# A change to a kernel

A Trainium2 kernel in raw Bass. Each change is traced through the code before it is run; then its result is given, and at the end why.

## The inputs

From the reference program:

~~~python
kernel_name = 'mk_audio_tower_d1_tok_audfeat512_r4_6a5901'
~~~

The reference program's inputs, by name, type and shape:

~~~text
x: float32 [64, 750, 32]
L0_tok_W: float32 [128, 512]
L0_tok_b: float32 [128]
L0_attn_w_qkv: float32 [1536, 128]
L0_attn_reattn_w: float32 [8, 8]
L0_attn_ln_g: float32 [8]
L0_attn_ln_b: float32 [8]
L0_attn_w_out: float32 [128, 512]
L0_attn_b_out: float32 [128]
L0_ffn_gate_w: float32 [8, 128]
L0_ffn_w1: float32 [8, 128, 128]
L0_ffn_b1: float32 [8, 128]
L0_ffn_w2: float32 [8, 128, 128]
L0_ffn_b2: float32 [8, 128]
L0_ffn_sw1: float32 [128, 128]
L0_ffn_sb1: float32 [128]
L0_ffn_sw2: float32 [128, 128]
L0_ffn_sb2: float32 [128]
~~~

## The kernel

This version passes the check below. Parts that the changes do not touch are left out, as marked.

~~~python
from contextlib import ExitStack
import numpy as np
import concourse.bass as bass
from concourse import mybir
F32 = mybir.dt.float32
F32R = mybir.dt.float32r
ALU = mybir.AluOpType
ACT = mybir.ActivationFunctionType
AX_X = mybir.AxisListType.X
B, T, C = 64, 750, 32
PATCH, STRIDE = 16, 8
D = 128
N = (T - PATCH) // STRIDE + 1
HEADS, DH = 8, 64
E = 8
SLOTS = 4
NG = B // SLOTS
W = SLOTS * N
NS = 96
# ... lines 20 to 22 left out
IC = 16
CHUNKS = 6
STARTS = [0, 15, 30, 46, 61, 76]
HALF = CHUNKS // 2
LN_EPS = 1e-5
N_ROUTE = 18
# ... lines 29 to 37 stand in the diff
        first += width
    return starts, first
# ... lines 40 to 44 left out
STEPS = [
    ("dots", 0), ("max", 0), ("mix", 0), ("sq", 0), "Z7", "Z6", ("exa", 0), ("av", 0), "Z2", ("ev", 0), "Z5",
    ("exb", 0), ("rstd", 0), ("inv", 0), ("scale", 0), "Z4", "Z3", ("dots", 1), ("max", 1), "XE", ("av", 1),
    ("mix", 1), "H2", ("ev", 1), "Z0", ("exa", 1), ("sq", 1), ("exb", 1), "XO", "OP", "H1", "shift", ("inv", 1),
# ... lines 49 to 58 stand in the diff
LAG.update({f"Z{e}": -2 for e in range(E + 1)})
LAG.update({f"H{k}": -2 for k in range(E // 2 + 1)})
LAG["XS"] = 1
NO_FILL = ("shift", "hold", "NH", "NH2", "R2", "R3", "XS", "H0", "H1", "H2", "H3", "H4")
FILLS = [step for step in STEPS if isinstance(step, str) and step not in NO_FILL]
EXPERTS = tuple(f"Z{e}" for e in range(E))
UNITS = ("H0", "H1", "H2", "H3", "H4")
NBANK = 3
BANK = {step: n % NBANK for n, step in enumerate(FILLS)}
LAYOUT = ("prepT", "prepB", "pA0", "pA1", "prepW", "prepX", "prepO", "pM", "pD", "prepE")
SPLIT_STEPS = ("prepT", "pA0", "pA1", "prepW", "prepO")
RAW_SPLITS = ("prepT", "prepW", "prepO")
FIRST, STEADY, END = -1, 2, NG - 2
# ... lines 72 to 79 left out
ORDER_0 = [
    ("dots", 0), "V3", ("max", 0), ("exa", 0), ("exb", 0), ("inv", 0), "XE", "XO", ("dots", 1), ("max", 1),
# ... lines 82 to 88 stand in the diff
    ("dots", 0), "Z8", ("max", 0), ("exa", 0), ("exb", 0), ("mix", 0), "Z7", "Z3", "Z4", ("dots", 1), ("max", 1),
    ("sq", 0), ("exa", 1), ("rstd", 0), ("av", 0), ("exb", 1), "Z1", "Z2", ("scale", 0), ("inv", 0), ("ev", 0), "Z6",
# ... lines 91 to 102 left out
def order(G):
    if isinstance(G, int) and G == 0:
        return ORDER_0
    if isinstance(G, int) and G >= LAST - len(ORDERS_END):
        return ORDERS_END[G - LAST]
    return STEPS
def first_hidden(G):
    return next((step for step in order(G) if step[0] == "Z"), None)
# ... lines 111 to 118 stand in the diff
def layout_banks():
    last_use = {bank: -1 for bank in range(NBANK)}
    chosen = {}
    for n, step in enumerate(SETUP):
        if step in BANK:
            last_use[BANK[step]] = n
        elif step in LAYOUT and not step.startswith("prep"):
# ... lines 126 to 130 left out
def fills_before(step, G, more=0):
    if step in LAYOUT or (isinstance(G, int) and G == FIRST):
# ... lines 133 to 145 left out
def audio_tower(nc, x, tables, tok_raw, qk_raw, wv_raw, wo_raw, w1_raw, w2_raw, weights_dram, out):
    with ExitStack() as ctx:
        def sb(name, shape, dt=F32):
            return ctx.enter_context(nc.sbuf_tensor(name, shape, dt))
        def split(name, shape):
            return sb(name + "_hi", shape, F32R), sb(name + "_lo", shape, F32R)
        def sem(name):
            return ctx.enter_context(nc.semaphore(name))
# ... lines 154 to 158 left out
        def column(name, rows=128):
            first, count = TABLE[name]
            return table[0:rows, first:first + count]
        ident = column("ident")
        vecT = column("vecT")
        diag16 = column("diag16")
        mixw = column("mixw")
# ... lines 166 to 175 stand in the diff
        mixc = sb("mixc", [128, HEADS])
        mixk = sb("mixk", [128, HEADS, IC])
        tokT = split("tokT", [128, KT, 128])
        woT_split = split("woT_split", [128, 4, 128])
        wvT = split("wvT", [128, 4, 128])
# ... lines 181 to 183 left out
        w1_split = split("w1_split", [128, E + 1, 128])
        gate_both = sb("gate_both", [128, 2 * E], F32R)
        gateT = gate_both[:, 0:E], gate_both[:, E:2 * E]
        b1_diag = sb("b1_diag", [128, E, 128])
        b1_neg = sb("b1_neg", [128, E])
        still = sb("still", [128, SLOTS])
        b2_all = sb("b2_all", [128, 128], F32R)
# ... lines 191 to 205 stand in the diff
        yT = sb("yT", [128, 2 * SLOTS, HALF, HEADS, IC])
        v_sb = sb("v_sb", [N, SLOTS, HEADS * DH])
        negmax = sb("negmax", [128, CHUNKS])
        sums = sb("sums", [128, 2, CHUNKS])
# ... lines 210 to 212 left out
        sq = sb("sq", [N, CHUNKS, HEADS, IC])
        sum4 = sb("sum4", [N, CHUNKS, 4, IC])
        sum2 = sb("sum2", [N, CHUNKS, 2, IC])
        sumsq = sb("sumsq", [N, CHUNKS, IC])
        lnvar = sb("lnvar", [N, CHUNKS, IC])
# ... lines 218 to 236 stand in the diff
        act1 = sb("act1", [128, E + 1, W])
        act1_split = split("act1_split", [128, E + 1, W])
        def blocks(buffer, first, count):
            flat = buffer.rearrange("p e w -> p (e w)")
            return flat[:, 128 * first:128 * (first + count)].rearrange("p (k m) -> p k m", m=128)
# ... lines 242 to 249 stand in the diff
        rest_loaded = sem("rest_loaded")
        tok_loaded = sem("tok_loaded")
# ... lines 252 to 258 left out
        stored = sem("stored")
# ... lines 260 to 273 left out
        oT_high = sem("oT_high")
# ... lines 275 to 287 left out
        rstd_ready = [sem(f"rstd_ready{k}") for k in range(2)]
        xsum_ready = sem("xsum_ready")
# ... lines 290 to 295 stand in the diff
        held = sem("held")
        weights_flat = sem("weights_flat")
# ... lines 298 to 304 left out
        def products(out, stationary, moving, start=True, stop=True):
            (s_hi, s_lo), (m_hi, m_lo) = stationary, moving
            nc.tensor.matmul(out, s_hi, m_hi, start=start, stop=False)
            nc.tensor.matmul(out, s_hi, m_lo, start=False, stop=False)
            return nc.tensor.matmul(out, s_lo, m_hi, start=False, stop=stop)
# ... lines 310 to 313 left out
        def wait_filled(eng, step, G=0):
            at_least(eng, filled[BANK[step]], fills_before(step, G, 1))
        def wait_emptied(eng, step, G=0):
            if step in LAYOUT or present(step, G):
                at_least(eng, emptied[BANK[step]], fills_before(step, G, 1))
        def wait_free(eng, step, G=0):
            at_least(eng, emptied[BANK[step]], fills_before(step, G))
        def wait_read(eng, G, earlier, step=None):
# ... lines 322 to 335 left out
        def chunked(ps):
            whole = ps[:, 0:W]
# ... lines 338 to 341 left out
        def values():
            return ps_av[:, 0:NS * HEADS // 2].rearrange("p (k n) -> p k n", n=NS)[:, :, 0:N]
# ... lines 344 to 353 left out
        def low_units(eng, step, G):
# ... lines 355 to 357 left out
            eng.wait_ge(units_high, len(UNITS) * (G + LAG[step]) + before + 1)
            hi, lo = [m[:, two, :] for m in act1_split]
            eng.tensor_tensor(lo, act1[:, two, :], hi.bitcast(F32), ALU.subtract).then_inc(units_ready, 1)
        def bank(step):
            return ps_fill[BANK[step]]
        def run(eng, do, prepare=None):
# ... lines 364 to 375 left out
                iteration(G)
            for step, G in TAIL:
# ... lines 378 to 384 stand in the diff
            def load(g):
                for rows in (slice(0, SPREAD_ROWS), slice(SPREAD_ROWS, NP2)):
                    sp.dma_start(xin[rows, :, :], x_pairs[rows, bass.ds(SLOTS * g, SLOTS), :]).then_inc(x_loaded, 16)
            sp.dma_start(table[:, 0:EARLY], tables[:, 0:EARLY]).then_inc(table_loaded, 16)
            load(0)
            sp.dma_start(tok_sb, tok_raw).then_inc(tok_loaded, 16)
            sp.dma_start(qkv[:, 0:8, :], qk_raw[:, 0:8, :]).then_inc(qkv_loaded, 16)
            sp.dma_start(wv_sb, wv_raw).then_inc(wv_loaded, 16)
            sp.dma_start(table[:, EARLY:], tables[:, EARLY:]).then_inc(rest_loaded, 16)
            sp.dma_start(wo_sb, wo_raw).then_inc(wo_loaded, 16)
            sp.dma_start(qkv[:, 8:12, :], qk_raw[:, 8:12, :]).then_inc(v_rows_loaded, 16)
            sp.dma_start(w1_sb, w1_raw).then_inc(experts_loaded, 16)
            sp.dma_start(w2_sb, w2_raw).then_inc(experts_loaded, 16)
            def do(step, G):
                if step == "XO" and exists(G + 2, NG):
                    wait_filled(sp, "XO", G)
                    load(G + 2)
                if step == "CT":
                    g = G + LAG[step]
                    sp.wait_ge(weights_flat, g + 1)
                    sp.dma_start(weights_dram, flat[:, :]).then_inc(weights_stored, 16)
                    sp.wait_ge(weights_stored, 16 * g + 16)
                    sp.dma_start(spread[:, :, :].rearrange("p e w -> p (e w)"),
                                 bass.AP(tensor=weights_dram.tensor, offset=0, ap=[[0, 128], [1, E * W]]))\
# ... lines 409 to 417 stand in the diff
        def _(pe):
            def fill(step, G=0):
                wait_free(pe, step, G)
                return bank(step)
            def transposes(step, G, pieces):
                for o, i, d in pieces:
                    last = pe.transpose(o, i, d)
                last.then_inc(filled[BANK[step]], 1)
            def prepare(step):
# ... lines 427 to 438 left out
                if step in ("pA0", "pA1"):
                    half = int(step[2])
                    rows = slice(DH * half, DH * half + DH)
                    for k in range(4):
                        last = pe.matmul(columns[k], qkv[rows, k, :], qkv[rows, 4 + k, :], start=True, stop=True)
                    last.then_inc(filled[BANK[step]], 1)
                elif step == "pD":
# ... lines 446 to 448 left out
                    last.then_inc(filled[BANK["pD"]], 1)
                else:
                    for k in range(4):
                        last = pe.matmul(ps[:, 0:128], qkv[:, 8 + k, :], woTb[:, k, :], start=(k == 0), stop=(k == 3))
                    last.then_inc(filled[BANK["pM"]], 1)
            def attention(kind, b, s):
                if kind == "dots":
                    g = G_of[0]
                    if s == 0:
                        wait_read(pe, g, [(f"Y{h}", 1) for h in range(HEADS)])
                        pe.wait_ge(xT_ready, g + 1)
# ... lines 460 to 469 stand in the diff
                        pe.wait_ge(mixk_ready, 1)
                    pe.wait_ge(probs_ready, b + 1)
# ... lines 472 to 487 left out
            def do(step, G):
                if isinstance(step, tuple):
# ... lines 490 to 497 stand in the diff
                if step in NO_FILL:
                    return
                g = G + LAG[step]
                if isinstance(G, int) and G == FIRST:
                    for weight in {"Y0": ["pA0", "pA1"], "BS": ["pM"]}.get(step, []):
                        wait_emptied(pe, weight)
                    if step in ("TK", "V0"):
                        pe.wait_ge(split_ready, nth({"TK": "prepT", "V0": "prepW"}[step], RAW_SPLITS))
# ... lines 506 to 519 left out
                operands = {
                    "TK": [("XE", 0), ("XO", 0)],
                    "TH": [("TK", 0)],
                    "TH2": [("OP", 0)],
                    "TX": [("TH", 0)],
                    "TX2": [("TH2", 0)],
                    "Y0": [("TX", 0)],
                    "V0": [("TX", 0)],
                    "RT": [("TX2", 0)],
                    first_hidden(G): [("TX2", 1)],
                    "YF": [("CT", 1)],
                    "OT": [("YF", 0)],
# ... lines 532 to 539 left out
                elif step == "TK":
                    for k in range(KT):
                        rows = [m[:, :, k // 2:k // 2 + N] for m in (xe, xo)[k % 2]]
# ... lines 543 to 561 stand in the diff
                elif step == "OP":
                    for k in range(4):
                        last = products(ps[:, 0:W], [w[:, k, :] for w in woT_split], [m[:, k, :, :] for m in oT],
# ... lines 565 to 581 stand in the diff
                    units = [unit for unit in order(G) if unit in UNITS]
                    for ahead, unit in enumerate(units):
                        pe.wait_ge(units_ready, len(UNITS) * g + ahead + 1)
                        k = int(unit[1])
                        for e in range(2 * k, min(2 * k + 2, E + 1)):
                            last = products(ps[:, 0:W], [w[:, e, :] for w in w2_split],
                                            [m[:, e, :] for m in act1_split], False,
# ... lines 589 to 596 stand in the diff
            def empty(step, G, dst, src, **kw):
                wait_filled(act, step, G)
                act.activation(dst, src, kw.pop("func", ACT.Copy), **kw).then_inc(emptied[BANK[step]], 1)
# ... lines 600 to 609 left out
            def square(b):
                act.wait_ge(mix_ready, b + 1)
                at_least(act, sumsq_ready, b)
                act.activation(sq[:, :, :, :].rearrange("p (a c) g i -> p a (c g i)", a=2),
                               ps_mix[0:N, :, 0:128 * HALF], ACT.Square).then_inc(sq_ready, 1)
# ... lines 615 to 624 left out
            def prepare(step):
                if step in SPLIT_STEPS:
                    hi, _, scale, value = weight_parts(step)
# ... lines 628 to 635 left out
                    act.activation(hi, value, ACT.Copy, scale=scale).then_inc(weight_high, 1)
            def do(step, G):
                if isinstance(step, tuple):
                    kind, s = step
                    b = SLOTS * G + s - BEHIND[kind]
                    if kind in ("exa", "exb"):
# ... lines 642 to 648 stand in the diff
                        attention_rstd(b)
                    return
                g = G + LAG[step]
                if step == "R2":
                    act.wait_ge(route, N_ROUTE * g + 2)
                    act.activation(exl[:, :, :], shift_l[:, :, :], ACT.Exp).then_inc(exl_ready, 1)
                if step[0] == "H":
# ... lines 656 to 663 left out
                    act.activation(act1_split[0][:, two, :], act1[:, two, :], ACT.Copy).then_inc(units_high, 1)
# ... lines 665 to 671 left out
                elif step == "TK":
                    at_least(act, shifted, G + 1)
                    empty(step, G, hT[:, :, :].rearrange("p s n -> p (s n)"), ps[:, 0:W], func=ACT.Identity,
# ... lines 675 to 684 stand in the diff
                    act.activation(combT[0:ROWS_CT, :], ps[0:ROWS_CT, 0:W], ACT.Copy).then_inc(high_ready[2], 1)
# ... lines 686 to 692 stand in the diff
                    act.activation(act1[:, E, :], ps[:, 0:W], ACT.Relu, bias=vecT[:, E:E + 1])\
# ... lines 694 to 700 stand in the diff
            def empty(step, G, dst, src):
                wait_filled(dve, step, G)
                dve.tensor_copy(dst, src).then_inc(emptied[BANK[step]], 1)
            dve.wait_ge(pool_consts, 1)
            dve.wait_ge(table_loaded, 16)
            steps = [0]
            def halves(hi, lo, value):
                dve.tensor_copy(hi, value).then_inc(halved, 1)
                steps[0] += 1
                dve.wait_ge(halved, steps[0])
                return dve.tensor_tensor(lo, value, hi.bitcast(F32), ALU.subtract)
            def prepare(step):
# ... lines 713 to 722 left out
                if step in SPLIT_STEPS:
                    hi, lo, scale, value = weight_parts(step)
# ... lines 725 to 727 left out
                    last.then_inc(split_ready if step in RAW_SPLITS else emptied[BANK[step]], 1)
                if step == "prepB":
                    dve.wait_ge(b1_cleared, 1)
                    dve.tensor_scalar(b1_neg[:, :], vecT[:, 0:E], -1.0, None, ALU.mult)
                    whole = b1_diag[:, :, :]
# ... lines 733 to 737 left out
                if step == "pM":
                    wait_filled(dve, "pM")
                    dve.tensor_copy(M[:, :], bank("pM")[:, 0:128]).then_inc(emptied[BANK["pM"]], 1)
                if step == "prepX":
                    dve.wait_ge(rest_loaded, 16)
                    dve.tensor_reduce(mixmean[:, 0:1], mixw, AX_X, ALU.add).then_inc(prep, 1)
                    dve.wait_ge(prep, 1)
                    dve.tensor_scalar(mixmean[:, 1:2], mixmean[:, 0:1], 1.0 / HEADS, None, ALU.mult).then_inc(prep, 1)
                    dve.wait_ge(prep, 2)
                    dve.tensor_scalar(mixc[:, :], mixw, mixmean[:, 1:2], None, ALU.subtract).then_inc(prep, 1)
# ... lines 748 to 751 left out
                if step == "prepE":
                    dve.wait_ge(rest_loaded, 16)
                    wait_filled(dve, "pD")
                    low = slice((COPIES - 1) * COPY, (COPIES - 1) * COPY + E)
                    for r in range(COPIES):
                        rows = slice(COPY * r, COPY * r + E)
                        last = dve.tensor_tensor(b2_sb[rows, :], bank("pD")[rows, 0:128], b2_sb[rows, :], ALU.add)
                    last.then_inc(emptied[BANK["pD"]], 1)
                    wait_emptied(dve, "pD")
                    for r in range(COPIES):
                        rows = slice(COPY * r, COPY * r + E)
# ... lines 763 to 765 left out
                    dve.wait_ge(halved, steps[0])
                    dve.tensor_tensor(b2_all[low, :], b2_sb[low, :], b2_all[low, :].bitcast(F32), ALU.subtract)\
                       .then_inc(experts_ready, 1)
            def norm_stats(k, step, G):
# ... lines 770 to 790 stand in the diff
                steps = [{"RT": 0, "R2": 2, "R3": 12}[step]]
                def link(ins):
                    steps[0] += 1
# ... lines 794 to 803 stand in the diff
                       .then_inc(emptied[BANK["RT"]], 1)
                    wait_emptied(dve, "RT", G)
# ... lines 806 to 820 left out
                else:
# ... lines 822 to 824 left out
                    link(dve.tensor_tensor(key1[:, :, :], exl[:, :, :], hot1[:, :, :], ALU.mult))
                    link(dve.tensor_reduce(top[:, 5, :], key1[:, :, :], AX_X, ALU.add))
# ... lines 827 to 836 stand in the diff
                at_least(dve, exp_ready, b)
                scores = ps_dots[:, :, 0:HALF * NS].rearrange("p a (c j) -> p a c j", c=HALF)
                dve.tensor_reduce(negmax[:, :].rearrange("p (a c) -> p a c", a=2),
                                  scores[:, :, :, 0:N], AX_X, ALU.max, negate=True).then_inc(max_ready, 1)
            def invert_sums(b, s):
                dve.wait_ge(exp_ready, b + 1)
                at_least(dve, probs_ready, b - 1)
                dve.reciprocal(rinv[:, s % 2, :], sums[:, s % 2, :]).then_inc(rinv_ready, 1)
# ... lines 845 to 860 left out
            def do(step, G):
                if isinstance(step, tuple):
# ... lines 863 to 867 left out
                        invert_sums(b, s)
                    if kind == "scale":
# ... lines 870 to 876 stand in the diff
                    routing(step, G)
                if step == "XS":
                    dve.wait_ge(xT_ready, G + LAG[step] + 1)
# ... lines 880 to 890 left out
                elif step in ("XE", "XO"):
                    dve.wait_ge(patch_high, 2 * g + 1 + (step == "XO"))
# ... lines 893 to 900 stand in the diff
                    at_least(dve, held, g)
                    at_least(dve, shifted, G)
                    wait_filled(dve, step, G)
                    for s in range(SLOTS):
                        last = dve.scalar_tensor_tensor(out=h2T[:, s, :], in0=ps[:, N * s:N * s + N],
                                                        scalar=bias_old[:, s:s + 1], in1=hT_old[:, s, :],
                                                        op0=ALU.add, op1=ALU.add)
                    last.then_inc(emptied[BANK[step]], 1)
# ... lines 909 to 915 stand in the diff
                    wait_filled(dve, step, G)
                    dve.tensor_scalar(bias[:, :], ps[:, 0:SLOTS], vecT[:, 11:12], None, ALU.add)\
                       .then_inc(emptied[BANK[step]], 1)
                elif step == "CT":
                    dve.wait_ge(high_ready[2], g + 1)
                    low = combT[COPY:COPY + E, :]
                    dve.tensor_tensor(low, ps[COPY:COPY + E, 0:W], low.bitcast(F32), ALU.subtract)\
                       .then_inc(emptied[BANK[step]], 1)
                elif step in EXPERTS:
# ... lines 925 to 929 left out
                    dve.scalar_tensor_tensor(out=act1[:, e, :], in0=ps[:, 0:W], scalar=b1_neg[:, e:e + 1],
                                             in1=spread[:, e, :], op0=ALU.max, op1=ALU.mult).then_inc(emptied[BANK[step]], 1)
                elif step == "YF":
                    dve.wait_ge(held, g + 1)
                    wait_filled(dve, step, G)
                    dve.scalar_tensor_tensor(out=fT[:, :, :].rearrange("p s n -> p (s n)"), in0=ps[:, 0:W],
                                             scalar=vecT[:, 9:10], in1=h2T_held[:, :, :].rearrange("p s n -> p (s n)"),
                                             op0=ALU.add, op1=ALU.add).then_inc(emptied[BANK[step]], 1)
# ... lines 938 to 943 stand in the diff
            pool.memset(combine[:, :, :], 0.0)
# ... lines 945 to 948 left out
            def prepare(step):
                if step == "prepE":
                    pool.wait_ge(experts_loaded, 32)
                    for n, ((hi, lo), raw) in enumerate([(w1_split, w1_sb), (w2_split, w2_sb)]):
                        pool.tensor_scalar(hi[:, :, :], raw, 1.0, 0.0, ALU.mult, ALU.add).then_inc(experts_high, 1)
# ... lines 954 to 956 left out
            def do(step, G):
                if isinstance(step, tuple):
                    kind, s = step
                    b = SLOTS * G + s - BEHIND[kind]
                    if kind == "inv":
                        pool.wait_ge(rinv_ready, b + 1)
                        at_least(pool, mix_ready, b - 1)
                        pool.tensor_tensor(probs[:, s % 2, :, :], ex[:, s % 2, :, :],
                                           rinv[:, s % 2, :].unsqueeze(2).broadcast_to([128, CHUNKS, N]),
                                           ALU.mult).then_inc(probs_ready, 1)
# ... lines 967 to 978 left out
                if step == "XS":
                    g = G + LAG[step]
# ... lines 981 to 987 stand in the diff
                    g = G + LAG[step]
# ... lines 989 to 992 left out
                    pool.tensor_copy(h2T_held[:, :, :], h2T[:, :, :]).then_inc(held, 1)
                if step in ("NH", "NH2"):
# ... lines 995 to 1004 stand in the diff
                    pool.tensor_tensor(bias_old[:, :], bias[:, :], ones[:, :], ALU.mult)
                    pool.tensor_copy(hT_old[:, :, :], hT[:, :, :]).then_inc(shifted, 1)
            run(pool, do, prepare)
def layouts(inputs):
    x, tok_W, tok_b, w_qkv, reattn_w, ln_g, ln_b, w_out, b_out, gate_w, w1, b1, w2, b2, sw1, sb1, sw2, sb2 = [
        np.asarray(inputs[name]) for name in _INS]
# ... lines 1011 to 1013 left out
    for name, value in [
# ... lines 1015 to 1017 left out
            ("ln_g", np.broadcast_to(ln_g, (128, HEADS))),
# ... lines 1019 to 1025 stand in the diff
    for r in range(COPIES):
        tables[COPY * r:COPY * r + E, first:first + count] = b2
# ... lines 1028 to 1046 left out
~~~

## The check

Each version is built for the chip and then run in the instruction-level simulator with its race detector on. The run must end, and the outputs must be finite and agree with the reference within bounds. A version can fail by a data race, a semaphore race, a deadlock, NaN or inf, wrong values, a read of memory that it has not written, or a refusal by the build. The simulator fills memory that was never written with NaN and refuses most reads of bytes that still belong to an earlier tile.

## Change 1, to the kernel above

~~~diff
--- before.py
+++ after.py
@@ -29,9 +29,16 @@
 COPY = 32
 SPREAD_ROWS = 80
 COPIES = 3
+TILES = 3
+R = 128
+WP = TILES * R
+PLACE = (0, 3, 1, 2)
+V_TILES = {"V0": (0, 0), "V2": (1, 2), "V3": (2, 3)}
+V_READ = {0: [("V2", 1)], 1: [("V3", 1)], 2: [("V0", 1)], 3: [("V0", 1), ("V2", 0), ("V3", 0)]}
+SPLIT_SLOT = 1
 def table_columns():
     widths = [("ident", 128), ("vecT", 12), ("gate", E), ("ln_g", HEADS), ("ln_b", HEADS // 2), ("diag16", IC),
-              ("mixw", HEADS), ("b2", 128), ("rev", SLOTS * E)]
+              ("mixw", HEADS), ("b2", 128), ("rev", TILES * E)]
     starts, first = {}, 0
     for name, width in widths:
         starts[name] = (first, width)
@@ -49,10 +56,10 @@
     "Z1", ("dots", 2), ("max", 2), ("rstd", 1), "H3", ("scale", 1), ("exa", 2), "TK", ("exb", 2), "TH2", "Z8", "TH",
     ("mix", 2), ("dots", 3), "NH2", "NH", ("av", 2), ("sq", 2), "TX2", "H0", "V2", "V3", ("inv", 2), ("max", 3),
     ("exa", 3), "RT", "H4", ("rstd", 2), "R2", ("scale", 2), "R3", "TX", ("ev", 2), "YF", ("mix", 3), "CT", "XS",
-    "Y4", ("av", 3), ("sq", 3), "Y7", ("exb", 3), "Y3", "Y2", ("inv", 3), "V1", "Y6", "Y1", ("rstd", 3), "Y0", "Y5",
+    "Y4", ("av", 3), ("sq", 3), "Y7", ("exb", 3), "Y3", "Y2", ("inv", 3), "Y6", "Y1", ("rstd", 3), "Y0", "Y5",
     "OT", ("scale", 3), "V0", ("ev", 3), "hold", "BS",
 ]
-LAG = {"XE": 1, "XO": 1, "TK": 1, "TH": 1, "NH": 1, "TX": 1, "BS": 1, "V0": 1, "V1": 1, "V2": 0, "V3": 0,
+LAG = {"XE": 1, "XO": 1, "TK": 1, "TH": 1, "NH": 1, "TX": 1, "BS": 1, "V0": 1, "V2": 0, "V3": 0,
        "OP": -1, "TH2": -1, "NH2": -1, "TX2": -1, "RT": -1, "R2": -1, "R3": -1, "CT": -1, "hold": -1, "YF": -2, "OT": -2,
        "shift": 0}
 LAG.update({f"Y{h}": 1 for h in range(HEADS)})
@@ -82,7 +89,7 @@
     ("exa", 1), ("mix", 1), "shift", ("sq", 1), ("exb", 1), "TK", ("rstd", 1), ("dots", 2), ("inv", 1), ("max", 2),
     ("exa", 2), ("scale", 1), "TH", "NH", "V2", ("exb", 2), ("mix", 2), ("av", 2), ("sq", 2), ("dots", 3), ("ev", 2),
     ("max", 3), "TX", ("rstd", 2), ("inv", 2), ("scale", 2), "Y1", "Y7", "XS", ("exa", 3), "Y3", ("exb", 3),
-    ("av", 3), ("ev", 3), ("mix", 3), "V1", "Y5", ("sq", 3), "Y4", "Y0", "Y6", "Y2", ("rstd", 3), ("inv", 3),
+    ("av", 3), ("ev", 3), ("mix", 3), "Y5", ("sq", 3), "Y4", "Y0", "Y6", "Y2", ("rstd", 3), ("inv", 3),
     ("scale", 3), "V0", "BS",
 ]
 ORDERS_END = [[
@@ -111,8 +118,8 @@
 def last_expert(G):
     return [step for step in order(G) if step in EXPERTS][-1]
 SETUP = [
-    "XE", "XO", "prepT", "TK", "prepB", "pA0", "pA1", "TH", "prepW", "NH", "prepO", "TX", "pM", "prepX", "V0",
-    "Y2", "pD", "prepE", "Y3", "Y0", "Y1", "Y5", "Y7", "XS", "Y4", "Y6", "V1", "BS",
+    "XE", "XO", "prepT", "TK", "prepB", "pA0", "pA1", "TH", "prepW", "NH", "prepO", "TX", "XS", "pM", "prepX",
+    "Y2", "Y3", "Y0", "Y1", "Y5", "Y7", "V0", "Y4", "Y6", "BS", "pD", "prepE",
 ]
 def nth(step, steps):
     return [other for other in SETUP if other in steps].index(step) + 1
@@ -166,10 +173,10 @@
         lng = column("ln_g")
         lnb = column("ln_b")
         b2_sb = column("b2", 2 * COPY + E)
-        rev = column("rev", N).rearrange("p (s e) -> p s e", s=SLOTS)
+        rev = column("rev").rearrange("p (t e) -> p t e", t=TILES)
         eps = sb("eps", [128, SLOTS])
         ones = sb("ones", [128, SLOTS])
-        scratch = sb("scratch", [N, 1])
+        scratch = sb("scratch", [R, 1])
         minus_half = sb("minus_half", [128, SLOTS])
         qkv = sb("qkv", [128, 12, 128])
         mixmean = sb("mixmean", [128, 2])
@@ -191,15 +198,17 @@
         xin = sb("xin", [NP2, SLOTS, PAIRS])
         xe = split("xe", [128, SLOTS, NP2])
         xo = split("xo", [128, SLOTS, NP2])
-        hT = sb("hT", [128, SLOTS, N])
+        hT_tiles, h2T_tiles, fT_tiles = [sb(name, [128, WP]) for name in ("hT", "h2T", "fT")]
+        hT, h2T, fT = [m[:, 0:W].rearrange("p (s n) -> p s n", n=N) for m in (hT_tiles, h2T_tiles, fT_tiles)]
         hT_old = sb("hT_old", [128, SLOTS, N])
-        stats = [sb(f"stats{k}", [N, SLOTS, 6]) for k in range(2)]
-        mv = [sb(f"mv{k}", [N, SLOTS, 2]) for k in range(2)]
-        vare = [sb(f"vare{k}", [N, SLOTS]) for k in range(2)]
-        rstd = [sb(f"rstd{k}", [N, SLOTS]) for k in range(2)]
-        xn = [sb(f"xn{k}", [N, SLOTS, 128]) for k in range(2)]
+        stats = [sb(f"stats{k}", [R, TILES, 6]) for k in range(2)]
+        mv = [sb(f"mv{k}", [R, TILES, 2]) for k in range(2)]
+        vare = [sb(f"vare{k}", [R, TILES]) for k in range(2)]
+        rstd = [sb(f"rstd{k}", [R, TILES]) for k in range(2)]
+        xn = [sb(f"xn{k}", [R, TILES, 128]) for k in range(2)]
         xT = sb("xT", [128, W])
-        xT_split = split("xT_split", [128, W])
+        xT_split = split("xT_split", [128, WP])
+        xV = split("xV", [128, TILES, R])
         xsum = sb("xsum", [128, SLOTS])
         bias = sb("bias", [128, SLOTS])
         bias_old = sb("bias_old", [128, SLOTS])
@@ -218,19 +227,18 @@
         arstd = sb("arstd", [N, CHUNKS, IC])
         aT = sb("aT", [N, 2, HEADS * N])
         oT = split("oT", [128, HEADS // 2, SLOTS, N])
-        h2T = sb("h2T", [128, SLOTS, N])
         h2T_held = sb("h2T_held", [128, SLOTS, N])
-        x2T = split("x2T", [128, W])
-        logit = sb("logit", [N, SLOTS, E])
-        shift_l = sb("shift_l", [N, SLOTS, E])
-        exl = sb("exl", [N, SLOTS, E])
-        key1 = sb("key1", [N, SLOTS, E])
-        hot1 = sb("hot1", [N, SLOTS, E])
-        rest = sb("rest", [N, SLOTS, E])
-        key2 = sb("key2", [N, SLOTS, E])
-        hot2 = sb("hot2", [N, SLOTS, E])
-        top = sb("top", [N, 8, SLOTS])
-        combine = sb("combine", [N, SLOTS, 128])
+        x2T = split("x2T", [128, WP])
+        logit = sb("logit", [R, TILES, E])
+        shift_l = sb("shift_l", [R, TILES, E])
+        exl = sb("exl", [R, TILES, E])
+        key1 = sb("key1", [R, TILES, E])
+        hot1 = sb("hot1", [R, TILES, E])
+        rest = sb("rest", [R, TILES, E])
+        key2 = sb("key2", [R, TILES, E])
+        hot2 = sb("hot2", [R, TILES, E])
+        top = sb("top", [R, 8, TILES])
+        combine = sb("combine", [R, TILES, 128])
         combT = sb("combT", [128, W], F32R)
         flat = sb("flat", [E, W])
         spread = sb("spread", [128, E, W])
@@ -242,8 +250,7 @@
         w1_sb = blocks(act1[:, :, :], 0, E + 1)
         w2_sb = blocks(act1[:, :, :], E + 1, E + 1)
         tok_sb, wv_sb, wo_sb, wv_g, woTb = [blocks(spread[:, :, :], 4 * k, 4) for k in range(5)]
-        fT = sb("fT", [128, SLOTS, N])
-        ostage = sb("ostage", [N, SLOTS, 128])
+        ostage = sb("ostage", [R, TILES, 128])
         filled = [sem(f"filled{k}") for k in range(NBANK)]
         emptied = [sem(f"emptied{k}") for k in range(NBANK)]
         table_loaded = sem("table_loaded")
@@ -290,6 +297,7 @@
         high_ready = [sem(f"high_ready{k}") for k in range(3)]
         patch_high = sem("patch_high")
         xT_ready = sem("xT_ready")
+        xV_ready = sem("xV_ready")
         units_high = sem("units_high")
         units_ready = sem("units_ready")
         shifted = sem("shifted")
@@ -378,7 +386,8 @@
                 do(step, G)
         x_rows = x.rearrange("b t c -> b (t c)")
         x_pairs = x_rows[:, 0:NP2 * PAIRS].rearrange("b (p k) -> p b k", p=NP2)
-        out_rows = out.rearrange("b p d -> p b d")
+        out_rows = out.rearrange("b p d -> (b p) d").rearrange("(g t) d -> t g d", t=W)
+        out_tiles = out_rows[0:2 * R, :, :].rearrange("(k p) g d -> p k g d", p=R)
         block = ctx.enter_context(nc.Block())
         @block.sync
         def _(sp):
@@ -409,9 +418,10 @@
                       .then_inc(weights_spread, 16)
                 if step == "OT":
                     wait_emptied(sp, "OT", G)
-                    for rows in (slice(0, SPREAD_ROWS), slice(SPREAD_ROWS, N)):
-                        sp.dma_start(out_rows[rows, bass.ds(SLOTS * (G - 2), SLOTS), :],
-                                     ostage[rows, :, :]).then_inc(stored, 16)
+                    sp.dma_start(out_tiles[:, :, bass.ds(G - 2, 1), :], ostage[:, 0:2, :].unsqueeze(2))\
+                      .then_inc(stored, 16)
+                    sp.dma_start(out_rows[2 * R:W, bass.ds(G - 2, 1), :], ostage[0:W - 2 * R, 2:3, :])\
+                      .then_inc(stored, 16)
             run(sp, do)
             sp.wait_ge(stored, 32 * NG)
         @block.tensor
@@ -460,10 +470,10 @@
                     at_least(pe, exp_ready, b)
                     for c in range(CHUNKS):
                         o = NS * (c % HALF)
-                        rows = yT[:, 2 * s + c // HALF, c % HALF, :, :].rearrange("p h i -> p (h i)")
+                        rows = yT[:, 2 * PLACE[s] + c // HALF, c % HALF, :, :].rearrange("p h i -> p (h i)")
                         for r in range(0, 128, DH):
                             last = pe.matmul(ps_dots[r:r + DH, c // HALF, o:o + N], rows[:, r:r + DH],
-                                             xT[:, N * s:N * s + N], start=True, stop=True)
+                                             xT[:, N * PLACE[s]:N * PLACE[s] + N], start=True, stop=True)
                     last.then_inc(dots_ready, 1)
                 elif kind == "mix":
                     if isinstance(b, int) and b == 0:
@@ -490,8 +500,8 @@
                     kind, s = step
                     G_of[0] = G
                     if kind == "av":
-                        vs = (s - 2) % SLOTS
-                        wait_emptied(pe, f"V{vs}", G - 1)
+                        for values_step, back in V_READ[s]:
+                            wait_emptied(pe, values_step, G - back)
                     if kind in ("dots", "mix", "av"):
                         attention(kind, SLOTS * G + s - BEHIND[kind], s)
                     return
@@ -543,19 +553,19 @@
                         last = products(ps[:, 0:W], [w[:, k, :] for w in tokT], rows, k == 0, k == KT - 1)
                     last.then_inc(done, 1)
                 elif step in ("TH", "TH2"):
-                    src = hT if step == "TH" else h2T
-                    transposes(step, G, [(ps[0:N, 128 * s:128 * s + 128], src[:, s, :], ident)
-                                         for s in range(SLOTS)])
+                    src = hT_tiles if step == "TH" else h2T_tiles
+                    transposes(step, G, [(ps[:, R * t:R * t + R], src[:, R * t:R * t + R], ident)
+                                         for t in range(TILES)])
                 elif step in ("TX", "TX2"):
                     src = xn[step == "TX2"]
-                    transposes(step, G, [(ps[:, N * s:N * s + N], src[:, s, :], ident[0:N, 0:N])
-                                         for s in range(SLOTS)])
+                    transposes(step, G, [(ps[:, R * t:R * t + R], src[:, t, :], ident) for t in range(TILES)])
                 elif step[0] == "Y" and step != "YF":
                     products(ps[:, 0:W], [a[:, int(step[1]), :] for a in A], [m[:, 0:W] for m in xT_split])\
                         .then_inc(done, 1)
                 elif step[0] == "V":
-                    o = N * int(step[1])
-                    products(ps[0:N, :], [m[:, o:o + N] for m in xT_split], [w[:, :, :] for w in wvT])\
+                    if step == "V0":
+                        pe.wait_ge(xV_ready, g + 1)
+                    products(ps[:, :], [m[:, V_TILES[step][0], :] for m in xV], [w[:, :, :] for w in wvT])\
                         .then_inc(done, 1)
                 elif step == "BS":
                     pe.matmul(ps[:, 0:SLOTS], M[:, :], xsum[:, :], start=True, stop=True).then_inc(done, 1)
@@ -565,17 +575,16 @@
                                         k == 0, k == 3)
                     last.then_inc(done, 1)
                 elif step == "RT":
-                    for s in range(SLOTS):
-                        x_hi, x_lo = [m[:, N * s:N * s + N] for m in x2T]
-                        o = 2 * E * s
-                        pe.matmul(ps[0:N, o:o + 2 * E], x_hi, gate_both[:, :], start=True, stop=False)
-                        last = pe.matmul(ps[0:N, o:o + E], x_lo, gateT[0], start=False, stop=True)
+                    for t in range(TILES):
+                        x_hi, x_lo = [m[:, R * t:R * t + R] for m in x2T]
+                        o = 2 * E * t
+                        pe.matmul(ps[:, o:o + 2 * E], x_hi, gate_both[:, :], start=True, stop=False)
+                        last = pe.matmul(ps[:, o:o + E], x_lo, gateT[0], start=False, stop=True)
                     last.then_inc(done, 1)
                 elif step == "CT":
-                    transposes(step, G, [(ps[:, N * s:N * s + N], combine[:, s, :], ident[0:N, 0:N])
-                                         for s in range(SLOTS)])
+                    transposes(step, G, [(ps[:, R * t:R * t + R], combine[:, t, :], ident) for t in range(TILES)])
                 elif step[0] == "Z":
-                    products(ps[:, 0:W], [w[:, int(step[1]), :] for w in w1_split], [m[:, :] for m in x2T])\
+                    products(ps[:, 0:W], [w[:, int(step[1]), :] for w in w1_split], [m[:, 0:W] for m in x2T])\
                         .then_inc(done, 1)
                 elif step == "YF":
                     pe.matmul(ps[:, 0:W], b2_all[:, :], combT[:, :], start=True, stop=False)
@@ -589,8 +598,8 @@
                                             unit == units[-1] and e == min(2 * k + 1, E))
                     last.then_inc(done, 1)
                 elif step == "OT":
-                    transposes(step, G, [(ps[0:N, 128 * s:128 * s + 128], fT[:, s, :], ident)
-                                         for s in range(SLOTS)])
+                    transposes(step, G, [(ps[:, R * t:R * t + R], fT_tiles[:, R * t:R * t + R], ident)
+                                         for t in range(TILES)])
             run(pe, do, prepare)
         @block.scalar
         def _(act):
@@ -642,7 +651,7 @@
                         softmax_exp(b, s, int(kind == "exb"))
                     if kind == "ev":
                         act.wait_ge(av_ready, b + 1)
-                        act.activation(oT[0][:, :, (s - 2) % SLOTS, :], values(), ACT.Copy).then_inc(oT_high, 1)
+                        act.activation(oT[0][:, :, PLACE[(s - 2) % SLOTS], :], values(), ACT.Copy).then_inc(oT_high, 1)
                     if kind == "sq":
                         square(b)
                     if kind == "rstd":
@@ -675,10 +684,10 @@
                           bias=vecT[:, 10:11])
                 elif step == "TX":
                     wait_filled(act, step, G)
-                    act.activation(xT_split[0][:, :], ps[:, 0:W], ACT.Copy).then_inc(high_ready[0], 1)
+                    act.activation(xT_split[0][:, 0:W], ps[:, 0:W], ACT.Copy).then_inc(high_ready[0], 1)
                 elif step == "TX2":
                     wait_filled(act, step, G)
-                    act.activation(x2T[0][:, :], ps[:, 0:W], ACT.Copy).then_inc(high_ready[1], 1)
+                    act.activation(x2T[0][:, 0:W], ps[:, 0:W], ACT.Copy).then_inc(high_ready[1], 1)
                 elif step == "CT":
                     wait_filled(act, step, G)
                     act.activation(flat[:, :], ps[0:E, 0:W], ACT.Copy).then_inc(weights_flat, 1)
@@ -686,7 +695,12 @@
                 elif step in ("Y0", "Y2", "Y4", "Y6"):
                     empty(step, G, yT[:, :, :, int(step[1]), :], chunked(ps))
                 elif step in ("V0", "V2", "V3"):
-                    empty(step, G, v_sb[:, int(step[1]), :], ps[0:N, :])
+                    tile, slot = V_TILES[step]
+                    rows = min(COPY, N - COPY * tile)
+                    wait_filled(act, step, G)
+                    act.activation(v_sb[:, slot, :], ps[0:N, :], ACT.Copy)
+                    act.activation(v_sb[COPY * tile:COPY * tile + rows, SPLIT_SLOT, :], ps[NS:NS + rows, :], ACT.Copy)\
+                       .then_inc(emptied[BANK[step]], 1)
                 elif step == f"Z{E}":
                     at_least(act, units_ready, len(UNITS) * g)
                     wait_filled(act, step, G)
@@ -694,7 +708,7 @@
                        .then_inc(emptied[BANK[step]], 1)
                 elif step == "OT":
                     at_least(act, stored, 32 * g)
-                    empty(step, G, ostage[:, :, :].rearrange("p s n -> p (s n)"), ps[0:N, :])
+                    empty(step, G, ostage[:, :, :].rearrange("p t d -> p (t d)"), ps[:, 0:WP])
             run(act, do, prepare)
         @block.vector
         def _(dve):
@@ -770,21 +784,21 @@
                 g = G + LAG[step]
                 ps = bank(step)
                 wait_filled(dve, step, G)
-                for s in range(SLOTS):
-                    last = dve.bn_stats(stats[k][:, s, :], ps[0:N, 128 * s:128 * s + 128])
+                for t in range(TILES):
+                    last = dve.bn_stats(stats[k][:, t, :], ps[:, R * t:R * t + R])
                 last.then_inc(stats_ready[k], 1)
                 dve.wait_ge(stats_ready[k], g + 1)
                 dve.memset(scratch[:, :], 0.0)
-                for s in range(SLOTS):
-                    last = dve.bn_aggr(mv[k][:, s, :], stats[k][:, s, :])
+                for t in range(TILES):
+                    last = dve.bn_aggr(mv[k][:, t, :], stats[k][:, t, :])
                 last.then_inc(mv_ready[k], 1)
             def norm_apply(k, step, G):
                 g = G + LAG[step]
                 ps = bank(step)
                 dve.wait_ge(rstd_ready[k], g + 1)
-                for s in range(SLOTS):
-                    last = dve.tensor_scalar(xn[k][:, s, :], ps[0:N, 128 * s:128 * s + 128], mv[k][:, s, 0:1],
-                                             rstd[k][:, s:s + 1], ALU.subtract, ALU.mult)
+                for t in range(TILES):
+                    last = dve.tensor_scalar(xn[k][:, t, :], ps[:, R * t:R * t + R], mv[k][:, t, 0:1],
+                                             rstd[k][:, t:t + 1], ALU.subtract, ALU.mult)
                 last.then_inc(emptied[BANK[step]], 1)
             def routing(step, G):
                 g = G + LAG[step]
@@ -794,10 +808,10 @@
                     ins.then_inc(route, 1)
                     dve.wait_ge(route, N_ROUTE * g + steps[0])
                 def wide(a):
-                    return a.unsqueeze(2).broadcast_to([N, SLOTS, E])
+                    return a.unsqueeze(2).broadcast_to([R, TILES, E])
                 if step == "RT":
                     wait_filled(dve, "RT", G)
-                    sums = bank("RT")[0:N, 0:2 * SLOTS * E].rearrange("p (s r e) -> p r s e", s=SLOTS, r=2)
+                    sums = bank("RT")[:, 0:2 * TILES * E].rearrange("p (t r e) -> p r t e", t=TILES, r=2)
                     dve.tensor_copy(logit[:, :, :], sums[:, 1, :, :]).then_inc(logit_low, 1)
                     dve.wait_ge(logit_low, g + 1)
                     dve.tensor_tensor(logit[:, :, :], sums[:, 0, :, :], logit[:, :, :], ALU.add)\
@@ -827,10 +841,10 @@
                     link(dve.scalar_tensor_tensor(out=top[:, 6, :], in0=top[:, 4, :], scalar=1e-20, in1=top[:, 5, :],
                                                   op0=ALU.mult, op1=ALU.add))
                     link(dve.reciprocal(top[:, 7, :], top[:, 6, :]))
-                    rows = combine[0:N, :, 0:COPIES * COPY].rearrange("p s (r e) -> p s r e", r=COPIES)[:, :, :, 0:E]
+                    rows = combine[:, :, 0:COPIES * COPY].rearrange("p t (r e) -> p t r e", r=COPIES)[:, :, :, 0:E]
                     link(dve.tensor_tensor(
-                        rows, key1[:, :, :].unsqueeze(2).broadcast_to([N, SLOTS, COPIES, E]),
-                        top[:, 7, :].unsqueeze(2).unsqueeze(3).broadcast_to([N, SLOTS, COPIES, E]), ALU.mult))
+                        rows, key1[:, :, :].unsqueeze(2).broadcast_to([R, TILES, COPIES, E]),
+                        top[:, 7, :].unsqueeze(2).unsqueeze(3).broadcast_to([R, TILES, COPIES, E]), ALU.mult))
                 assert steps[0] == {"RT": 2, "R2": 12, "R3": N_ROUTE}[step]
             def scores_max(b):
                 dve.wait_ge(dots_ready, b + 1)
@@ -870,7 +884,7 @@
                         scale_mixed(b, s)
                     if kind == "ev":
                         dve.wait_ge(oT_high, b + 1)
-                        hi, lo = [m[:, :, (s - 2) % SLOTS, :] for m in oT]
+                        hi, lo = [m[:, :, PLACE[(s - 2) % SLOTS], :] for m in oT]
                         dve.tensor_tensor(lo, values(), hi.bitcast(F32), ALU.subtract).then_inc(oT_ready, 1)
                     return
                 if step in ("RT", "R2", "R3"):
@@ -893,8 +907,6 @@
                     hi, lo = [m[:, :, :] for m in (xe if step == "XE" else xo)]
                     dve.tensor_tensor(lo, patches(ps), hi.bitcast(F32), ALU.subtract)\
                        .then_inc(emptied[BANK[step]], 1)
-                elif step == "V1":
-                    empty(step, G, v_sb[:, 1, :], ps[0:N, :])
                 elif step in ("TH", "TH2"):
                     norm_stats(int(step == "TH2"), step, G)
                 elif step == "OP":
@@ -909,7 +921,7 @@
                 elif step in ("TX", "TX2"):
                     hi, lo = xT_split if step == "TX" else x2T
                     dve.wait_ge(high_ready[int(step == "TX2")], g + 1)
-                    dve.tensor_tensor(lo[:, :], ps[:, 0:W], hi[:, :].bitcast(F32), ALU.subtract)\
+                    dve.tensor_tensor(lo[:, 0:W], ps[:, 0:W], hi[:, 0:W].bitcast(F32), ALU.subtract)\
                        .then_inc(emptied[BANK[step]], 1)
                 elif step == "BS":
                     at_least(dve, shifted, G + 1)
@@ -938,6 +950,12 @@
             run(dve, do, prepare)
         @block.gpsimd
         def _(pool):
+            for tile in (hT_tiles, h2T_tiles, fT_tiles):
+                pool.memset(tile[:, W:WP], 0.0)
+            for tile in x2T + xT_split:
+                pool.memset(tile[:, W:WP].bitcast(F32), 0.0)
+            for tile in xV:
+                pool.memset(tile[:, :, N:NS].bitcast(F32), 0.0)
             pool.memset(minus_half[:, :], -0.5)
             pool.memset(ones[:, :], 1.0)
             pool.memset(eps[:, :], LN_EPS).then_inc(pool_consts, 1)
@@ -981,7 +999,13 @@
                     wait_emptied(pool, "TX", G)
                     at_least(pool, xsum_ready, g)
                     hi, lo = [m[:, :].bitcast(F32) for m in xT_split]
-                    pool.tensor_tensor(xT[:, 0:W], hi, lo, ALU.add).then_inc(xT_ready, 1)
+                    pool.tensor_tensor(xT[:, 0:W], hi[:, 0:W], lo[:, 0:W], ALU.add).then_inc(xT_ready, 1)
+                    for packed, part in zip(xV, (hi, lo)):
+                        whole = part[:, 0:TILES * N].rearrange("p (t n) -> p t n", n=N)
+                        thirds = part[:, TILES * N:TILES * N + NS].rearrange("p (t n) -> p t n", n=COPY)
+                        pool.tensor_copy(packed[:, :, 0:N], whole)
+                        last = pool.tensor_copy(packed[:, :, NS:NS + COPY], thirds)
+                    last.then_inc(xV_ready, 1)
                 if step in UNITS:
                     low_units(pool, step, G)
                 if step == "hold":
@@ -995,10 +1019,10 @@
                     k = int(step == "NH2")
                     g = G + LAG[step]
                     pool.wait_ge(mv_ready[k], g + 1)
-                    pool.tensor_tensor(vare[k][:, :], mv[k][:, :, 1], eps[0:N, :], ALU.add)\
+                    pool.tensor_tensor(vare[k][:, :], mv[k][:, :, 1], eps[:, 0:TILES], ALU.add)\
                         .then_inc(vare_ready[k], 1)
                     pool.wait_ge(vare_ready[k], g + 1)
-                    pool.tensor_tensor(rstd[k][:, :], vare[k][:, :], minus_half[0:N, :], ALU.pow)\
+                    pool.tensor_tensor(rstd[k][:, :], vare[k][:, :], minus_half[:, 0:TILES], ALU.pow)\
                         .then_inc(rstd_ready[k], 1)
                 if step == "shift":
                     wait_read(pool, G, [("OP", 0), ("TK", 1), ("BS", 1)])
@@ -1019,7 +1043,7 @@
             ("ln_b", np.repeat(ln_b.reshape(4, 2).T, DH, axis=0)),
             ("diag16", np.tile(np.eye(IC), (HEADS, 1))),
             ("mixw", np.repeat(reattn_w, IC, axis=0)),
-            ("rev", np.broadcast_to(np.tile(np.arange(E, 0, -1), SLOTS), (128, SLOTS * E)))]:
+            ("rev", np.broadcast_to(np.tile(np.arange(E, 0, -1), TILES), (128, TILES * E)))]:
         first, count = TABLE[name]
         tables[:, first:first + count] = value
     first, count = TABLE["b2"]
~~~

### Trace

1. Hunks in order.
 - Constants: `TILES = 3`, `R = 128`, `WP = 384`, `PLACE`, `V_TILES`, `V_READ`; `rev` has 24 columns.
 - `STEPS`, `LAG`, `ORDER_0` lose "V1", so `FILLS`, and with it `BANK`, is renumbered.
 - `SETUP`: "XS" earlier, "V0" after six Y steps, "pD" and "prepE" last.
 - Buffers: `hT`, `h2T`, `fT` become views of [128, 384] tiles; statistics, router and `ostage` become [128, 3, ..]; `xV` and `xV_ready` are new.
 - SP: output as two DMAs on row tiles.
 - PE: `dots` by `PLACE`, `av` by `V_READ`, TH/TX/RT/CT/OT by tile, V from `xV`.
 - ACT: V emptied in two copies; `ev` by `PLACE`; OT.
 - DVE: statistics, routing, `ev`, TX widths; V1 removed.
 - Pool: pad memsets, `xV` copies, `eps` slices.

2. Sizes. N = 734//8 + 1 = 92, W = 368, WP = 384. In `xV` tile t, columns 0..91 hold tokens 92t..92t+91, 92..95 are zeroed, and 96..127 hold tokens 276+32t onward. The last third reads columns 340..371; 368..371 are zeroed by the pad memset. The split sample gets rows 32, 32 and 28, at partitions 0, 32 and 64 of `v_sb`, from PSUM partition 96. These add up to 92.

3. Does sample order stay consistent? Slots 0, 2, 3 come from tiles 0, 1, 2, and slot 1 from position 3. `PLACE = (0, 3, 1, 2)` maps the same way in `dots`, `yT` and both `ev` writes. `xsum`, `bias` and OP keep position order. This closes.

4. Pads. Is a pad read before its write? `pool.memset(tile[:, W:WP], 0.0)` comes before the `pool_consts` increment on Pool, DVE waits on it, DVE empties XE and XO, and PE's TK waits for those. TH follows TK. Pad tokens give mean 0, variance 0 and a finite rstd from `eps`, so no NaN starts there.

5. `v_sb`. Could `av` read slot 1 early? For s=3 it waits V0 at G-1 and V2, V3 at G; in `STEPS` V2 and V3 come before ("av", 3), and in `ORDER_0` too. The next V0 is behind ("av", 3) in PE order, and the Trainium skill states that matmuls start and complete in program order. ACT is strict FIFO, so the increment on the second copy covers the first. The rest of `ORDERS_END` is left out.

6. `xV` overwrite. Pool's XS waits for TX emptied; TX is after V2 and V3 on PE in both printed orders, so the old readers are done. V0 waits `xV_ready` g+1: 1 in setup, G+2 at trip G, and XS precedes it. ACT's next write of `xT_split` needs a later TX fill, behind that V0, so Pool's copies have finished reading. Closed.

7. Output. 64·92 = 5888 = 16·368 rows. The first DMA is [128, 2, 1, 128] on both sides; the second is [112, 1, 128]. 32 per group still matches `32 * g`. RT uses 48 columns, and each low product follows its own start matmul, so a cleared bank spoils no open sum.

8. Banks. The 33 remaining fills give: Z7 0, Z6 1, Z2 2, Z5 0, Z4 1, Z3 2, XE 0, Z0 1, XO 2, OP 0, Z1 1, TK 2, TH2 0, Z8 1, TH 2, TX2 0, V2 1, V3 2, RT 0, TX 1, YF 2, CT 0, Y4 1, Y7 2, Y3 0, Y2 1, Y6 2, Y1 0, Y0 1, Y5 2, OT 0, V0 1, BS 2. With V1 after Y2, the old values were V1 2, Y6 0, Y1 1, Y0 2, Y5 0, V0 2. So the Y steps after Y2 changed banks.

9. What orders a Y matmul behind the writers of `xT_split`? ACT writes the high half and DVE the low half, and DVE's write increments `emptied[BANK["TX"]]`. The printed `operands` name `"Y0": [("TX", 0)]` and `"V0": [("TX", 0)]`; no other Y step is named. Any other Y relies on an earlier PE wait, or on its own `wait_free`, for instance of a bank shared with TX.

10. Steady trip: the first Y after TX is Y4, bank 1, the same as TX. Its `wait_free` counts TX among the earlier fills, so TX must be emptied. Setup: V0 no longer comes first; Y2 does, in bank 1 too, so it also waits for TX. Both close through the bank.

11. Trip 0, `ORDER_0`: `"TX", ("rstd", 2), ("inv", 2), ("scale", 2), "Y1", "Y7", "XS", ("exa", 3), "Y3"`. Before the change Y1 was in bank 1, and `wait_free` held it until TX was emptied. Now Y1 is in bank 0, whose last fill in this order is XE, emptied long before. The three attention steps between are not among the kinds PE handles (`if kind in ("dots", "mix", "av")`), so no other wait falls there.

12. Does PE's own order help? No: PE completing the transposes only lets ACT and DVE begin copying them to `xT_split`. Y1 reads `[m[:, 0:W] for m in xT_split]` for group 1 while ACT and DVE write those bytes. Y7 (bank 2, last filled by TH) and Y3 (bank 0, after Y1) do not wait for TX either. The old contents are group 0's finite values, so NaN is not the first sign; an unordered read and write is.

13. Could a left-out line supply the wait? Lines 506 to 519 and 532 to 539 of PE's `do` are left out; the printed table gives the TX dependency only to Y0 and V0. On printed lines the gap stands.

14. Weighing: tile layout, pads, values, `xV` and stores close. The fault met first is at trip 0: Y1 loses the shared-bank wait when V1's removal renumbers the banks, and reads `xT_split` with nothing ordering it after the TX copies. The forecast is a data race, with doubt left by the hidden PE lines and the unseen end orders.

Verdict before the run: it fails with a data race (chance of passing: 36 in 100).

### Result

The version failed with a data race.

~~~text
RaceCondition: Single-core race (core 0)
WRITE(xT_split_hi) without proper synchronization with prior op READ(xT_split_hi) which is PE instruction #180, but this WRITE is only synchronized with PE instructions through #174.
Prior Instruction I-390 :  PE Matmult out=[dt.float32@ps_fill2_set:[[512, 128], [1, 368]]] in=[dt.float32r@xT_split_hi_set:[[384, 128], [1, 368]], dt.float32r@A_lo_set+896:[[1024, 128], [1, 128]]] start_tensor_calc=False stop_tensor_calc=True tile_size=(128, 128) tile_position=(0, 0)  update:S[filled2]++1
Current Instruction I-2003 : ACT Activation wait:S[filled1]>=8 out=[dt.float32r@xT_split_hi_set:[[384, 128], [1, 368]]] in=[dt.float32@ps_fill1_set:[[512, 128], [1, 368]], 0, 1, 0] func=ActivationFunctionType.Copy  update:S[high_ready0]++1
  Fi
~~~

## Why change 1 failed

Another version passed the same check. Against the failing version:

~~~diff
--- before.py
+++ after.py
@@ -68,6 +68,7 @@
 LAG["XS"] = 1
 NO_FILL = ("shift", "hold", "NH", "NH2", "R2", "R3", "XS", "H0", "H1", "H2", "H3", "H4")
 FILLS = [step for step in STEPS if isinstance(step, str) and step not in NO_FILL]
+SCORED = tuple(f"Y{h}" for h in range(HEADS))
 EXPERTS = tuple(f"Z{e}" for e in range(E))
 UNITS = ("H0", "H1", "H2", "H3", "H4")
 NBANK = 3
@@ -115,6 +116,9 @@
     return STEPS
 def first_hidden(G):
     return next((step for step in order(G) if step[0] == "Z"), None)
+def first_scored(G):
+    steps = SETUP if isinstance(G, int) and G == FIRST else order(G)
+    return next((step for step in steps if step in SCORED), None)
 def last_expert(G):
     return [step for step in order(G) if step in EXPERTS][-1]
 SETUP = [
@@ -533,7 +537,7 @@
                     "TH2": [("OP", 0)],
                     "TX": [("TH", 0)],
                     "TX2": [("TH2", 0)],
-                    "Y0": [("TX", 0)],
+                    first_scored(G): [("TX", 0)],
                     "V0": [("TX", 0)],
                     "RT": [("TX2", 0)],
                     first_hidden(G): [("TX2", 1)],
~~~

The rule, that engines are ordered through semaphores alone, comes from the skill page on the architecture; the pair comes from the message.

Both accesses belong to trip 0. I-390 reads `A_lo_set+896`, which is head 896/128 = 7, and increments `filled2`, so it is Y7's last product. I-2003 is ACT's TX copy, waiting `filled1`>=8. `ORDER_0` has TX, then Y1, then Y7, with no PE step between. Y7's last product is #180. Counting back three products each for Y7 and Y1 gives #174, the last TX transpose. ACT is synchronized exactly that far, so Y1 and Y7 read `xT_split` with nothing ordering them against the copies.

`operands` gives `"Y0": [("TX", 0)]`, but Y0 comes later. In the passing kernel Y1 shared bank 1 with TX, so `wait_free` held it until TX was emptied, and later Y matmuls followed on PE. Removing V1 renumbered `BANK`: Y1 fell to bank 0, last filled by XE, and Y7 is in bank 2.

The repair's `first_scored(G): [("TX", 0)]`, with `SCORED` and the helper, puts the wait on whichever Y comes first in each order. That is a cure.

A chip would be harmed: Y1 and Y7 could multiply group 0's tokens, or half-written ones, in place of group 1's.

The trace in hindsight. The forecast was right. Steps 8 and 11 decided it: the recounted banks, and Y1 moving from TX's bank 1 to bank 0. Step 11 leads with Y1 where the message names Y7, which step 12 also lists as unprotected. Step 12 is wrong about Y3. Y3 fills bank 0 after Y1, so `wait_free` holds it until Y1 is emptied. The printed ACT branch empties only the even Y steps and GpSimd cannot read PSUM, so that is DVE's work, and in `ORDER_0` DVE comes to it after its own TX write, which waits for ACT's. Y3 is therefore ordered behind TX indirectly. Step 13 rested on PE lines left out; the result settles that they hold no such wait. The end orders that steps 5 and 14 leave open are settled as far as the simulator goes by the repaired version's pass.

To carry over. When removing a step renumbers a rotating bank map, check each first reader of a buffer in every step order, the first trip's included, for an explicit wait on the writer in place of one it got by sharing the writer's bank.
